# Row-shift transpose padded to 96 rows, its row DMA rewritten with a plain partition source, and a small Pool instruction ahead of the causal mask

A Trainium2 kernel in raw Bass, reviewed for correctness before it was run.

## The reference

~~~python
import numpy as np
import jax
import jax.numpy as jnp
def _softmax(x, axis=-1):
    return jax.nn.softmax(x, axis=axis)
def _gelu(x):
    return jax.nn.gelu(x, approximate=True)
def _silu(x):
    return jax.nn.silu(x)
def _sigmoid(x):
    return jax.nn.sigmoid(x)
def _layernorm(x, axis=-1, eps=1e-05):
    m = jnp.mean(x, axis=axis, keepdims=True)
    v = jnp.var(x, axis=axis, keepdims=True)
    return (x - m) / jnp.sqrt(v + eps)
def _scatter_add(tgt, idx, src, axis=0):
    return tgt.at[idx].add(src)
def _segment_sum(src, seg, n):
    return jax.ops.segment_sum(src, seg, n)
kernel_name = 'mk_macaron_d2_jaxref_r8_87f0fd'
def setup_inputs(seed: int=0):
    np.random.seed(seed)
    _w = jnp.asarray
    def _L0_attn_setup():
        import jax, jax.numpy as jnp
        import numpy as np
        import math
        D_MODEL = 128
        N_HEADS = 16
        HEAD_DIM = D_MODEL // N_HEADS
        BAND_RADIUS = 2
        BAND_VAL = 0.1
        def _band_mask(S, dtype):
            i = jnp.arange(S)
            band = (jnp.abs(i[:, None] - i[None, :]) <= BAND_RADIUS).astype(dtype) * BAND_VAL
            return band[None, None, :, :]
        key = jax.random.key(seed)
        ks = jax.random.split(key, 12)
        B, S = (4, 256)
        scale = 1.0 / math.sqrt(D_MODEL)
        inp = {'x': jax.random.normal(ks[0], (B, S, D_MODEL), dtype=jnp.float32), 'ocr_context': jax.random.normal(ks[1], (B, S, D_MODEL), dtype=jnp.float32), 'Wq': jax.random.normal(ks[2], (D_MODEL, D_MODEL), dtype=jnp.float32) * scale, 'bq': jnp.zeros((D_MODEL,), dtype=jnp.float32), 'Wk': jax.random.normal(ks[3], (D_MODEL, D_MODEL), dtype=jnp.float32) * scale, 'bk': jnp.zeros((D_MODEL,), dtype=jnp.float32), 'Wv': jax.random.normal(ks[4], (D_MODEL, D_MODEL), dtype=jnp.float32) * scale, 'bv': jnp.zeros((D_MODEL,), dtype=jnp.float32), 'Wo': jax.random.normal(ks[5], (D_MODEL, D_MODEL), dtype=jnp.float32) * scale, 'bo': jnp.zeros((D_MODEL,), dtype=jnp.float32), 'ocr_bias': jax.random.normal(ks[6], (D_MODEL,), dtype=jnp.float32)}
        return inp
    _L0_attn_in = _L0_attn_setup()
    def _L0_ffn_setup():
        import jax, jax.numpy as jnp
        import numpy as np
        D_MODEL = 128
        M = 64
        INNER = 16
        key = jax.random.key(seed)
        ks = jax.random.split(key, 9)
        def init(k, shape, fan_in):
            bound = 1.0 / np.sqrt(fan_in)
            return jax.random.uniform(k, shape, jnp.float32, -bound, bound)
        x = jax.random.normal(ks[0], (16, 512, D_MODEL), dtype=jnp.float32)
        Win = init(ks[1], (D_MODEL, M), D_MODEL)
        bin_ = init(ks[2], (M,), D_MODEL)
        W1 = init(ks[3], (M, INNER), 1)
        b1 = init(ks[4], (M, INNER), 1)
        W2 = init(ks[5], (M, INNER), INNER)
        b2 = init(ks[6], (M,), INNER)
        Wout = init(ks[7], (M, D_MODEL), M)
        bout = init(ks[8], (D_MODEL,), M)
        return {'x': x, 'Win': Win, 'bin_': bin_, 'W1': W1, 'b1': b1, 'W2': W2, 'b2': b2, 'Wout': Wout, 'bout': bout}
    _L0_ffn_in = _L0_ffn_setup()
    def _L1_attn_setup():
        import jax, jax.numpy as jnp
        import numpy as np
        from math import sqrt
        N_HEAD = 16
        W_SCALE = 0.02
        def _reference_tuple_inner(x, W_dq, W_uq, W_dkv, W_uk, W_uv, W_o):
            B, T, C = x.shape
            nh = N_HEAD
            hs = C // nh
            n_kvl = W_dkv.shape[0]
            k_eff = (W_dq.T @ W_uq.T @ W_uk).reshape(nh, hs, n_kvl)
            v_eff = jnp.transpose((W_uv.T @ W_o.T).reshape(n_kvl, nh, hs), (1, 0, 2))
            c_kv = x @ W_dkv.T
            q = x @ W_dq.T @ W_uq.T
            q = q.reshape(B, T, nh, hs)
            q_lat = jnp.einsum('bqhd,hdl->bhql', q, k_eff)
            attn = jnp.einsum('bhql,bkl->bhqk', q_lat, c_kv) / sqrt(hs)
            causal = jnp.tril(jnp.ones((T, T), dtype=bool))
            attn = jnp.where(causal[None, None], attn, -jnp.inf)
            attn = jax.nn.softmax(attn, axis=-1)
            y_lat = jnp.einsum('bhqk,bkl->bhql', attn, c_kv)
            y = jnp.einsum('bhql,hld->bqhd', y_lat, v_eff).reshape(B, T, C)
            return (y, c_kv)
        key = jax.random.key(seed)
        ks = jax.random.split(key, 7)
        B, T, C = (2, 256, 128)
        QL, KVL = (64, 64)
        return {'x': jax.random.normal(ks[0], (B, T, C), dtype=jnp.float32), 'W_dq': jax.random.normal(ks[1], (QL, C), dtype=jnp.float32) * W_SCALE, 'W_uq': jax.random.normal(ks[2], (C, QL), dtype=jnp.float32) * W_SCALE, 'W_dkv': jax.random.normal(ks[3], (KVL, C), dtype=jnp.float32) * W_SCALE, 'W_uk': jax.random.normal(ks[4], (C, KVL), dtype=jnp.float32) * W_SCALE, 'W_uv': jax.random.normal(ks[5], (C, KVL), dtype=jnp.float32) * W_SCALE, 'W_o': jax.random.normal(ks[6], (C, C), dtype=jnp.float32) * W_SCALE}
    _L1_attn_in = _L1_attn_setup()
    def _L1_ffn_setup():
        import jax, jax.numpy as jnp
        import numpy as np
        BLOCK = 16
        _GRID = jnp.array([0.0, 0.5, 1.0, 1.5, 2.0, 3.0, 4.0, 6.0], dtype=jnp.float32)
        _MID = jnp.array([0.25, 0.75, 1.25, 1.75, 2.5, 3.5, 5.0], dtype=jnp.float32)
        def fp4_quant_dequant(x):
            shape = x.shape
            xb = x.reshape(shape[:-1] + (shape[-1] // BLOCK, BLOCK))
            scale = jnp.max(jnp.abs(xb), axis=-1, keepdims=True) / 6.0
            scale = jnp.maximum(scale, jnp.float32(1e-12))
            xn = xb / scale
            idx = jnp.searchsorted(_MID, jnp.abs(xn))
            q = _GRID[idx] * jnp.sign(xn) * scale
            return q.reshape(shape)
        def fp4_linear(x, w):
            xq = fp4_quant_dequant(x)
            wq = fp4_quant_dequant(w)
            return jnp.einsum('bsk,nk->bsn', xq, wq)
        key = jax.random.key(seed)
        k1, k2, k3, k4 = jax.random.split(key, 4)
        H, I = (128, 352)
        x = jax.random.normal(k1, (4, 512, H), dtype=jnp.float32)
        w_gate = jax.random.normal(k2, (I, H), dtype=jnp.float32) * 0.02
        w_up = jax.random.normal(k3, (I, H), dtype=jnp.float32) * 0.02
        w_down = jax.random.normal(k4, (H, I), dtype=jnp.float32) * 0.02
        return {'x': x, 'w_gate': w_gate, 'w_up': w_up, 'w_down': w_down}
    _L1_ffn_in = _L1_ffn_setup()
    _d = {'L0_attn_x': _L0_attn_in['x'], 'L0_attn_ocr_context': _L0_attn_in['ocr_context'], 'L0_attn_Wq': _L0_attn_in['Wq'], 'L0_attn_bq': _L0_attn_in['bq'], 'L0_attn_Wk': _L0_attn_in['Wk'], 'L0_attn_bk': _L0_attn_in['bk'], 'L0_attn_Wv': _L0_attn_in['Wv'], 'L0_attn_bv': _L0_attn_in['bv'], 'L0_attn_Wo': _L0_attn_in['Wo'], 'L0_attn_bo': _L0_attn_in['bo'], 'L0_attn_ocr_bias': _L0_attn_in['ocr_bias'], 'L0_ffn_Win': _L0_ffn_in['Win'], 'L0_ffn_bin_': _L0_ffn_in['bin_'], 'L0_ffn_W1': _L0_ffn_in['W1'], 'L0_ffn_b1': _L0_ffn_in['b1'], 'L0_ffn_W2': _L0_ffn_in['W2'], 'L0_ffn_b2': _L0_ffn_in['b2'], 'L0_ffn_Wout': _L0_ffn_in['Wout'], 'L0_ffn_bout': _L0_ffn_in['bout'], 'L1_attn_W_dq': _L1_attn_in['W_dq'], 'L1_attn_W_uq': _L1_attn_in['W_uq'], 'L1_attn_W_dkv': _L1_attn_in['W_dkv'], 'L1_attn_W_uk': _L1_attn_in['W_uk'], 'L1_attn_W_uv': _L1_attn_in['W_uv'], 'L1_attn_W_o': _L1_attn_in['W_o'], 'L1_ffn_w_gate': _L1_ffn_in['w_gate'], 'L1_ffn_w_up': _L1_ffn_in['w_up'], 'L1_ffn_w_down': _L1_ffn_in['w_down']}
    _x0 = _d['L0_attn_x']
    _d['L0_attn_x'] = jax.random.normal(jax.random.fold_in(jax.random.key(seed), 1), (8, 256, 128), dtype=_x0.dtype)
    del _x0
    return _d
def reference(L0_attn_x, L0_attn_ocr_context, L0_attn_Wq, L0_attn_bq, L0_attn_Wk, L0_attn_bk, L0_attn_Wv, L0_attn_bv, L0_attn_Wo, L0_attn_bo, L0_attn_ocr_bias, L0_ffn_Win, L0_ffn_bin_, L0_ffn_W1, L0_ffn_b1, L0_ffn_W2, L0_ffn_b2, L0_ffn_Wout, L0_ffn_bout, L1_attn_W_dq, L1_attn_W_uq, L1_attn_W_dkv, L1_attn_W_uk, L1_attn_W_uv, L1_attn_W_o, L1_ffn_w_gate, L1_ffn_w_up, L1_ffn_w_down):
    def _L0_attn_ref(x, ocr_context, Wq, bq, Wk, bk, Wv, bv, Wo, bo, ocr_bias):
        import jax, jax.numpy as jnp
        import numpy as np
        import math
        D_MODEL = 128
        N_HEADS = 16
        HEAD_DIM = D_MODEL // N_HEADS
        BAND_RADIUS = 2
        BAND_VAL = 0.1
        def _band_mask(S, dtype):
            i = jnp.arange(S)
            band = (jnp.abs(i[:, None] - i[None, :]) <= BAND_RADIUS).astype(dtype) * BAND_VAL
            return band[None, None, :, :]
        B, S, _ = x.shape
        q = x @ Wq.T + bq + ocr_bias
        k = x @ Wk.T + bk
        v = x @ Wv.T + bv
        q = q.reshape(B, S, N_HEADS, HEAD_DIM).transpose(0, 2, 1, 3)
        k = k.reshape(B, S, N_HEADS, HEAD_DIM).transpose(0, 2, 1, 3)
        v = v.reshape(B, S, N_HEADS, HEAD_DIM).transpose(0, 2, 1, 3)
        scores = jnp.einsum('bhsd,bhtd->bhst', q, k) / math.sqrt(HEAD_DIM)
        scores = scores + _band_mask(S, scores.dtype)
        attn = jax.nn.softmax(scores, axis=-1)
        out = jnp.einsum('bhst,bhtd->bhsd', attn, v)
        out = out.transpose(0, 2, 1, 3).reshape(B, S, D_MODEL)
        return out @ Wo.T + bo
    def _L0_ffn_ref(x, Win, bin_, W1, b1, W2, b2, Wout, bout):
        import jax, jax.numpy as jnp
        import numpy as np
        D_MODEL = 128
        M = 64
        INNER = 16
        s = jnp.einsum('btd,dm->btm', x, Win) + bin_
        h = jax.nn.relu(s[..., None] * W1 + b1)
        g = jnp.einsum('btmh,mh->btm', h, W2) + b2
        out = jnp.einsum('btm,md->btd', g, Wout) + bout
        return out
    def _L1_attn_ref(x, W_dq, W_uq, W_dkv, W_uk, W_uv, W_o):
        import jax, jax.numpy as jnp
        import numpy as np
        from math import sqrt
        N_HEAD = 16
        W_SCALE = 0.02
        def _reference_tuple_inner(x, W_dq, W_uq, W_dkv, W_uk, W_uv, W_o):
            B, T, C = x.shape
            nh = N_HEAD
            hs = C // nh
            n_kvl = W_dkv.shape[0]
            k_eff = (W_dq.T @ W_uq.T @ W_uk).reshape(nh, hs, n_kvl)
            v_eff = jnp.transpose((W_uv.T @ W_o.T).reshape(n_kvl, nh, hs), (1, 0, 2))
            c_kv = x @ W_dkv.T
            q = x @ W_dq.T @ W_uq.T
            q = q.reshape(B, T, nh, hs)
            q_lat = jnp.einsum('bqhd,hdl->bhql', q, k_eff)
            attn = jnp.einsum('bhql,bkl->bhqk', q_lat, c_kv) / sqrt(hs)
            causal = jnp.tril(jnp.ones((T, T), dtype=bool))
            attn = jnp.where(causal[None, None], attn, -jnp.inf)
            attn = jax.nn.softmax(attn, axis=-1)
            y_lat = jnp.einsum('bhqk,bkl->bhql', attn, c_kv)
            y = jnp.einsum('bhql,hld->bqhd', y_lat, v_eff).reshape(B, T, C)
            return (y, c_kv)
        return _reference_tuple_inner(x, W_dq, W_uq, W_dkv, W_uk, W_uv, W_o)[0]
    def _L1_ffn_ref(x, w_gate, w_up, w_down):
        import jax, jax.numpy as jnp
        import numpy as np
        BLOCK = 16
        _GRID = jnp.array([0.0, 0.5, 1.0, 1.5, 2.0, 3.0, 4.0, 6.0], dtype=jnp.float32)
        _MID = jnp.array([0.25, 0.75, 1.25, 1.75, 2.5, 3.5, 5.0], dtype=jnp.float32)
        def fp4_quant_dequant(x):
            shape = x.shape
            xb = x.reshape(shape[:-1] + (shape[-1] // BLOCK, BLOCK))
            scale = jnp.max(jnp.abs(xb), axis=-1, keepdims=True) / 6.0
            scale = jnp.maximum(scale, jnp.float32(1e-12))
            xn = xb / scale
            idx = jnp.searchsorted(_MID, jnp.abs(xn))
            q = _GRID[idx] * jnp.sign(xn) * scale
            return q.reshape(shape)
        def fp4_linear(x, w):
            xq = fp4_quant_dequant(x)
            wq = fp4_quant_dequant(w)
            return jnp.einsum('bsk,nk->bsn', xq, wq)
        gate = fp4_linear(x, w_gate)
        y = fp4_linear(x, w_up)
        h = jax.nn.silu(gate) * y
        return fp4_linear(h, w_down)
    x = L0_attn_x
    x = x + 0.5 * _L0_ffn_ref(_layernorm(x, axis=-1), L0_ffn_Win, L0_ffn_bin_, L0_ffn_W1, L0_ffn_b1, L0_ffn_W2, L0_ffn_b2, L0_ffn_Wout, L0_ffn_bout)
    x = x + _L0_attn_ref(_layernorm(x, axis=-1), L0_attn_ocr_context, L0_attn_Wq, L0_attn_bq, L0_attn_Wk, L0_attn_bk, L0_attn_Wv, L0_attn_bv, L0_attn_Wo, L0_attn_bo, L0_attn_ocr_bias)
    x = x + 0.5 * _L0_ffn_ref(_layernorm(x, axis=-1), L0_ffn_Win, L0_ffn_bin_, L0_ffn_W1, L0_ffn_b1, L0_ffn_W2, L0_ffn_b2, L0_ffn_Wout, L0_ffn_bout)
    x = x + 0.5 * _L1_ffn_ref(_layernorm(x, axis=-1), L1_ffn_w_gate, L1_ffn_w_up, L1_ffn_w_down)
    x = x + _L1_attn_ref(_layernorm(x, axis=-1), L1_attn_W_dq, L1_attn_W_uq, L1_attn_W_dkv, L1_attn_W_uk, L1_attn_W_uv, L1_attn_W_o)
    x = x + 0.5 * _L1_ffn_ref(_layernorm(x, axis=-1), L1_ffn_w_gate, L1_ffn_w_up, L1_ffn_w_down)
    return x
_drawn_inputs = setup_inputs
def setup_inputs(seed=0):
    import zlib
    import numpy as np
    out = dict(_drawn_inputs(seed))
    spreads = {'L0_attn_bq': (0.0, 0.585),
     'L0_attn_bk': (0.0, 0.8),
     'L0_attn_bv': (0.0, 0.1),
     'L0_attn_bo': (0.0, 0.1)}
    factors = {'L0_ffn_bin_': 8.0,
     'L1_attn_W_dq': 8.0,
     'L1_attn_W_uq': 8.0,
     'L1_attn_W_dkv': 8.0,
     'L1_attn_W_uk': 8.0,
     'L1_attn_W_uv': 8.0,
     'L1_attn_W_o': 8.0,
     'L1_ffn_w_gate': 5.845,
     'L1_ffn_w_up': 5.617,
     'L1_ffn_w_down': 5.64}
    for name, (base, spread) in spreads.items():
        noise = np.random.default_rng([zlib.crc32(name.encode()), seed]).standard_normal(out[name].shape)
        drawn = base * np.exp(spread * noise) if base else spread * noise
        out[name] = jnp.asarray(drawn.astype(out[name].dtype))
    for name, factor in factors.items():
        out[name] = (out[name] * factor).astype(out[name].dtype)
    return out
~~~

## The kernel before

This version passed the check below.

Parts that the change does not touch are left out, as marked.

~~~python
import numpy as np
import concourse.bass as bass
from concourse import mybir
from contextlib import ExitStack
B, S, D = 8, 256, 128
P = 128
H, HD = 16, 8
NT = B * S // P
M, INNER = 64, 16
KVL, QL = 64, 64
FI = 352
BLK = 16
NPART = 3
NQK = NPART * NPART * HD
NST = NQK + NPART
EPS = 1e-5
BAND = 2
BAND_UNIT = 10.0
QSCALE = BAND_UNIT / HD ** 0.5
HH = H // 2
HA = 9
HP = 11
NEG = -1e30
ROUND = 1.5 * 2.0 ** 22
EXP_BITS = 0x7F800000
TIE_DOWN = 1.0 - 2.0 ** -22
PACKED = [("bin2", 1), ("w1", INNER), ("b1", INNER), ("w2", INNER), ("b2", 1), ("win", M), ("wout", D), ("bout", D),
          ("wqT", D), ("wkT", D), ("wvT", D), ("woT", D), ("bq", 1), ("ocr", 1), ("bk", 1), ("bv", D), ("bo", D),
          ("wuk", KVL), ("wuv", KVL), ("lwoT", D), ("wdn", FI)]
PACKED64 = [("wdq", D), ("wuqT", D), ("wdkv", D)]
PK_FFN = sum(w for _, w in PACKED[:8])
def build(nc, A, out_d):
    f32, bf16, i32 = mybir.dt.float32, mybir.dt.bfloat16, mybir.dt.int32
    ALU, ACT, AX = mybir.AluOpType, mybir.ActivationFunctionType, mybir.AxisListType
    ctx = ExitStack()
    sems = {}
    def sem(name):
        if name not in sems:
            sems[name] = ctx.enter_context(nc.semaphore(name))
        return sems[name]
    with ctx:
        def sb(name, shape, dt=f32):
            return ctx.enter_context(nc.sbuf_tensor(name, shape, dt))
        psum = ctx.enter_context(nc.psum_tensor("psum", [P, 8, 512], f32))
        bank = [psum[:, i] for i in range(8)]
        x = sb("x", [P, NT, D])
        ident = sb("ident", [P, P])
        identb = sb("identb", [P, P], bf16)
        bandm = sb("bandm", [P, P + BAND], bf16)
        bandm2 = sb("bandm2", [P, P + BAND], bf16)
        maskqk = sb("maskqk", [P, P], bf16)
        mhalf = sb("mhalf", [P, 4])
        pk = sb("pk", [P, sum(w for _, w in PACKED)])
        pk64 = sb("pk64", [QL, sum(w for _, w in PACKED64)])
        def packed(tensor, layout, name):
            lo = sum(w for _, w in layout[:[k for k, _ in layout].index(name)])
            return tensor[:, lo:lo + dict(layout)[name]]
        bin2, w1, b1, w2, b2, win, wout, bout = (packed(pk, PACKED, k) for k in ("bin2", "w1", "b1", "w2", "b2", "win", "wout", "bout"))
        nb1 = sb("nb1", [P, INNER])
        w2b1 = sb("w2b1", [P, INNER])
        b2s = sb("b2s", [P, 1])
        b2e = sb("b2e", [P, 1])
        dw2 = sb("dw2", [P, HP, P])
        hbout = sb("hbout", [P, D])
        wqT, wkT, wvT, woT, bq, ocr, bk, bv, bo = (packed(pk, PACKED, k) for k in ("wqT", "wkT", "wvT", "woT", "bq", "ocr", "bk", "bv", "bo"))
        wuk, wuv, lwoT, wdn = (packed(pk, PACKED, k) for k in ("wuk", "wuv", "lwoT", "wdn"))
        wdq, wuqT, wdkv = (packed(pk64, PACKED64, k) for k in ("wdq", "wuqT", "wdkv"))
        bqs = sb("bqs", [D, 1])
        wq1 = sb("wq1", [D, D])
        wq1T = sb("wq1T", [D, D])
        keffT = sb("keffT", [KVL, D])
        veff = sb("veff", [KVL, D])
        wk1 = sb("wk1", [D, D])
        wv1 = sb("wv1", [D, D])
        wgn = sb("wgn", [P, 3, D])
        wun = sb("wun", [P, 3, D])
        wgT = sb("wgT", [D, FI])
        wuT = sb("wuT", [D, FI])
        wdT = sb("wdT", [P, 3, D])
        def two(name, shape, dt=f32):
            return [sb(f"{name}{i}", shape, dt) for i in range(2)]
        stat = two("stat", [P, 4, 6])
        mv = two("mv", [P, 4, 2])
        carrier = sb("carrier", [P, 1])
        veps = two("veps", [P, 4])
        rstd = two("rstd", [P, 4])
        xn = two("xn", [P, 4, D])
        xT = two("xT", [D, 512])
        s_sb = two("s_sb", [P, 256])
        h_sb = two("h_sb", [P, INNER, 256])
        g_sb = two("g_sb", [P, 256])
        hv = two("hv", [P, 256])
        hsum = two("hsum", [P, 256])
        qk_f = [two("q_f", [D, 2, S]), two("k_f", [D, 2, S])]
        qk_r = [sb("q_r", [D, 2, S]), sb("k_r", [D, 2, S])]
        parts = [[sb(f"{t}_parts{i}", [D, 2, NPART, S], bf16) for i in range(4)] for t in "qk"]
        q_dram = nc.dram_tensor("q_dram", (2, B, NPART, NPART, HD, H, S), bf16).ap()
        k_dram = nc.dram_tensor("k_dram", (2, B, NPART, HD, H, S), bf16).ap()
        v_all = sb("v_all", [P, NT, H, HD])
        v_b = two("v_b", [P, 2, H, 32])
        qst = [sb(f"qst{i}", [NST, HH, S], bf16) for i in range(4)]
        kst = [sb(f"kst{i}", [NST, HH, S], bf16) for i in range(4)]
        nm3 = two("nm3", [P, HH, 3])
        nm = two("nm", [P, HH, 2])
        nmr = sb("nmr", [P, HH * 2])
        zero = sb("zero", [P, NPART, HH * 2])
        nmb = sb("nmb", [P, NPART, HH * 2], bf16)
        nmp = two("nmp", [P, NPART, 2 * HH])
        nmT = two("nmT", [NPART * 2 * HH, P], bf16)
        pexp = [h_sb[0][:, 4 * i:4 * i + 4].rearrange("p (e a) c -> p e (a c)", e=2) for i in range(4)]
        ou = two("ou", [P, 2, 2, P])
        rsum = sb("rsum", [P, 2, HH, 1])
        o_sb = two("o_sb", [P, 2, H, HD])
        oT = sb("oT", [D, 2, P])
        def quant_buffers(tag, width):
            return {k: sb(f"{tag}_{k}", [P, width]) for k in "vptq"} | \
                   {k: sb(f"{tag}_{k}", [P, width // BLK]) for k in ("am", "sc0", "sc1", "rr", "rs")}
        hbuf = quant_buffers("hb", 2 * FI)
        xbuf = quant_buffers("xb", 2 * D)
        fx_q = two("fx_q", [P, 2 * D])
        band_f = xbuf["v"][:, 0:P + 2 * BAND]
        mask_f, mask_f2 = (xbuf["t"][:, i * P:(i + 1) * P] for i in range(2))
        fxT = two("fxT", [D, 2 * P])
        sg = sb("sg", [P, 2, FI])
        hh = sb("hh", [P, 2, FI])
        hq = two("hq", [P, 2, FI])
        hT = [parts[i][3][:].rearrange("p e k t -> p (e k t)").bitcast(f32).rearrange("p (c t) -> p c t", c=3) for i in range(2)]
        block = ctx.enter_context(nc.Block())
        def wait(eng, name, value):
            if isinstance(value, int) and value <= 0:
                return
            eng.wait_ge(sem(name), value)
        def step(eng, which, ph, k):
# ... lines 134 to 144 left out
        def ln_stats(dve, nu, par, lo, nt, ready):
# ... lines 146 to 155 left out
            dve.wait_ge(sem("ln_mv"), nu + 1)
            nc.vector.tensor_scalar(veps[par][:, 0:nt], mv[par][:, 0:nt, 1], EPS, None, ALU.add).then_inc(sem("ln_veps"), 1)
        def ln_norm(dve, nu, par, lo, nt, readers):
            dve.wait_ge(sem("ln_rstd"), nu + 1)
# ... lines 160 to 165 left out
        def ln_pool(pool, nu, par, nt):
            pool.wait_ge(sem("ln_veps"), nu + 1)
            nc.gpsimd.tensor_tensor(rstd[par][:, 0:nt], veps[par][:, 0:nt], mhalf[:, 0:nt], ALU.pow).then_inc(sem("ln_rstd"), 1)
        def xT_pe(pe, nu, tu, par):
            pe.wait_ge(sem("ln_xn"), nu + 1)
            wait(pe, "xT_copied", tu)
            for t in range(4):
                last = nc.tensor.transpose(bank[0][:, t * P:(t + 1) * P], xn[par][:, t], ident[:])
            last.then_inc(sem("xT_ps"), 1)
        def xT_act(act, tu, par, reader, count):
            act.wait_ge(sem("xT_ps"), tu + 1)
            wait(act, reader, count)
            nc.scalar.activation(xT[par][:], bank[0], ACT.Copy).then_inc(sem("xT_copied"), 1)
        def bias_pool(pool, lo, nt, bias, ready, value, done):
            pool.wait_ge(sem(ready), value)
            nc.gpsimd.tensor_tensor(tiles(lo, nt), tiles(lo, nt), bias[:].unsqueeze(1).to_broadcast([P, nt, D]), ALU.add).then_inc(sem(done), 1)
        G_FIRST = 3
        def ffn_phase(inst, nu0, tu0, x_ready, entry, quantise={}):
# ... lines 184 to 189 left out
            def pe_g(pe, u, par, js):
                if js[0] == 0:
                    wait(pe, "f_g", u - 1)
                for j in js:
# ... lines 194 to 197 left out
                    else:
                        pe.wait_ge(sem("f_sum"), (u + 1) * (INNER - HP))
                    last = nc.tensor.matmul(bank[2 + par][:, 0:256], dw2[:, j] if j < HP else ident[:],
                                            h_sb[par][:, j] if j < HP else hsum[par][:], start=(j == 0), stop=(j == HP))
                if js[-1] == HP:
# ... lines 203 to 222 left out
            def act_body(act, k, par, there):
# ... lines 224 to 233 left out
                if there(1):
                    u = k - 1
                    act.wait_ge(sem("f_gps"), u + 1)
                    wait(act, "f_ops", u - 1)
                    nc.scalar.activation(g_sb[1 - par][:], bank[3 - par][:, 0:256], ACT.Copy).then_inc(sem("f_g"), 1)
            def dve_hidden(dve, u, par):
                ns = INNER - HP
# ... lines 241 to 244 left out
                for i in range(ns):
# ... lines 246 to 254 left out
                    if i == 0:
                        ins = nc.vector.tensor_scalar(hsum[par][:], hv[i % 2][:], w2[:, j:j + 1], b2e[:, 0:1], ALU.mult, ALU.add)
                    else:
                        dve.wait_ge(sem("f_sum"), u * ns + i)
                        ins = nc.vector.scalar_tensor_tensor(hsum[par][:], hv[i % 2][:], w2[:, j:j + 1], hsum[par][:], ALU.mult, ALU.add)
                    ins.then_inc(sem("f_sum"), 1)
            def dve_body(dve, k, par, there):
# ... lines 262 to 268 left out
                if there(2):
# ... lines 270 to 272 left out
                    xs = tiles(4 * (u - f0), 4).rearrange("p (a t) d -> p a (t d)", a=2)
                    nc.vector.scalar_tensor_tensor(xs, psum[:, 4 + 2 * par:6 + 2 * par, 0:2 * P], 0.5, xs, ALU.mult, ALU.add).then_inc(sem("f_x"), 1)
            def pool_body(pool, k, par, there):
                if there(0):
# ... lines 277 to 282 left out
        NSAVE = 16 * 2 * (NPART + 1)
        def proj_phase(inst, nu0, tu0, x_ready, entry, prepare):
# ... lines 285 to 296 left out
            def act_first(act, u, par, which, tag):
# ... lines 298 to 302 left out
                if not l0:
                    how = dict(func=ACT.Copy)
                elif which == 0:
                    how = dict(func=ACT.Identity, bias=bqs[:, 0:1], scale=QSCALE)
# ... lines 307 to 310 left out
            def act_second(act, u, par, which, tag):
                act.wait_ge(sem(f"p_{tag}r"), u + 1)
                nc.scalar.activation(parts[which][u % 4][:, :, 1], qk_r[which][:], ACT.Copy).then_inc(sem(f"p_{tag}2"), 1)
            def split_first(eng, ops, u, par, which, tag):
                eng.wait_ge(sem(f"p_{tag}f"), u + 1)
# ... lines 316 to 320 left out
            def sp_save(sp, u, par):
                sp.wait_ge(sem("p_qparts"), u + 1)
                sp.wait_ge(sem("p_kparts"), u + 1)
                for e in range(2):
                    el = bass.ds(2 * (u - p0) + e, 1)
                    for j in range(NPART):
                        sp.dma_start(q_dram[inst, el, :, j].rearrange("a i d h t -> (a d h) i t"), parts[0][u % 4][:, e]).then_inc(sem(f"p_dram{u % 4}"), 16)
                    sp.dma_start(k_dram[inst, el].rearrange("a j d h t -> (a d h) j t"), parts[1][u % 4][:, e]).then_inc(sem(f"p_dram{u % 4}"), 16)
            def dve_v(dve, u, par):
                dve.wait_ge(sem("p_vps"), u + 1)
                for t in range(4):
                    dst = v_all[:, bass.ds(4 * (u - p0) + t, 1)].rearrange("p a h d -> p (a h) d")
                    src = bank[1][:, t * P:(t + 1) * P].rearrange("p (h d) -> p h d", h=H)
                    if l0:
                        last = nc.vector.tensor_tensor(dst, src, bv[:].rearrange("p (h d) -> p h d", h=H), ALU.add)
                    else:
                        last = nc.vector.tensor_copy(dst, src)
# ... lines 338 to 366 left out
            def pool_body(pool, k, par, there):
                if there(2):
                    split_second(pool, nc.gpsimd, k - 2, par, 0, "q")
                if there(0):
                    ln_pool(pool, k + (nu0 - p0), par, 4)
                if there(1):
                    split_first(pool, nc.gpsimd, k - 1, 1 - par, 0, "q")
                if l0 and there(0):
                    bias_pool(pool, 4 * (k - p0), 4, bo, "ln_xn", k + (nu0 - p0) + 1, "p_xb")
# ... lines 376 to 379 left out
        PR = HH // 2
        GR = HH // 4
        NSTACK = 16 * (1 + NPART)
        NROW = 16
        def attn_phase(inst):
            l0 = inst == 0
            q0 = 4 * inst
            b0 = 8 * inst
            masked, qm = inst == 1, q0
            def heads(slot):
                return HH * (slot % 2)
            def sp_stack(sp, qd, slot):
                bpar = slot // 2
                el = bass.ds(2 * (qd - q0) + bpar, 1)
                wait(sp, "a_t", PR * 4 * qd + PR * (slot - 3))
                hs = slice(heads(slot), heads(slot) + HH)
                sp.dma_start(qst[slot][0:NQK], q_dram[inst, el, :, :, :, hs].rearrange("a i j d h t -> (a i j d) h t")).then_inc(sem(f"a_stack{slot}"), 16)
                for i in range(NPART):
                    r = slice(i * NPART * HD, (i + 1) * NPART * HD)
                    sp.dma_start(kst[slot][r], k_dram[inst, el, :, :, hs].rearrange("a j d h t -> (a j d) h t")).then_inc(sem(f"a_stack{slot}"), 16)
            def pool_vb(pool, qd, bpar):
                wait(pool, "a_pv", GR * 4 * qd + GR * (2 * bpar - 2))
                nc.gpsimd.tensor_copy(v_b[bpar][:, :, :, 0:HD], v_all[:, bass.ds(4 * (qd - q0) + 2 * bpar, 2)]).then_inc(sem("a_vb"), 1)
            def sp_rows(sp, qd, slot):
                sp.wait_ge(sem("a_nTc"), 4 * qd + (slot + 1))
                sp.dma_start(qst[slot][NQK:NST].rearrange("i h (t q) -> i (h t) q", q=P),
                             nmT[slot % 2][:].rearrange_multi_partition("(i r) q -> i r q", i=NPART).to_physical()).then_inc(sem(f"a_row{slot}"), 16)
            def pe_scores(pe, qd, slot, p):
                if p == 0:
                    pe.wait_ge(sem(f"a_stack{slot}"), NSTACK * (qd + 1))
                for e in range(2):
                    h = 2 * p + e
                    wait(pe, "a_max", HH * 4 * qd + (HH * slot + h - 1))
                    ps = bank[e]
                    q, k = qst[slot][0:NQK, h], kst[slot][0:NQK, h]
                    if l0:
                        nc.tensor.matmul(ps[:, 0:S], q[:, 0:P], k[:, 0:S], start=True, stop=True)
                        last = nc.tensor.matmul(ps[:, S:2 * S], q[:, P:S], k[:, 0:S], start=True, stop=True)
                    else:
                        nc.tensor.matmul(ps[:, 0:P], q[:, 0:P], k[:, 0:P], start=True, stop=False)
                        nc.tensor.matmul(ps[:, 0:P], identb[:], maskqk[:], start=False, stop=True)
                        nc.tensor.matmul(ps[:, P:2 * P], q[:, P:S], k[:, 0:P], start=True, stop=True)
                        nc.tensor.matmul(ps[:, 2 * P:3 * P], q[:, P:S], k[:, P:S], start=True, stop=False)
                        last = nc.tensor.matmul(ps[:, 2 * P:3 * P], identb[:], maskqk[:], start=False, stop=True)
                    last.then_inc(sem("a_s"), 1)
            def pe_shifted(pe, qd, slot, p):
                if p == 0:
                    pe.wait_ge(sem(f"a_row{slot}"), NROW * (qd + 1))
                wait(pe, "a_exp", PR * 4 * qd + (PR * slot + p - 1))
                for e in range(2):
                    h = 2 * p + e
# ... lines 431 to 454 left out
                    v = v_b[bpar][:, :, heads(slot) + 4 * g + c]
                    nc.tensor.matmul(out[c], v[:, 0], pexp[2 * g + c // 2][:, c % 2, 0:S], start=True, stop=False)
                for c in range(4):
                    v = v_b[bpar][:, :, heads(slot) + 4 * g + c]
                    if l0:
                        last = nc.tensor.matmul(out[c], v[:, 1], pexp[2 * g + c // 2][:, c % 2, S:2 * S], start=False, stop=True)
                    else:
                        last = nc.tensor.matmul(out[c][:, P:S], v[:, 1], pexp[2 * g + c // 2][:, c % 2, S:S + P], start=False, stop=True)
                last.then_inc(sem("a_pv"), 1)
            def pe_ouT(pe, qd, slot):
                pe.wait_ge(sem("a_ou"), 4 * qd + (slot + 1))
                wait(pe, "a_o", 4 * qd + slot)
                if l0:
                    wait(pe, "a_y", 2 * qd + slot // 2)
                for g in range(2):
                    for qt in range(2):
                        last = nc.tensor.transpose(bank[3][:, (2 * qt + g) * P:(2 * qt + g + 1) * P], ou[slot % 2][:, g, qt], ident[:])
                last.then_inc(sem("a_ouT"), 1)
            def pe_maxT(pe, qd, slot):
                pe.wait_ge(sem("a_nmp"), 4 * qd + (slot + 1))
                wait(pe, "a_nTc", 4 * qd + slot)
                wait(pe, "a_o", 4 * qd + (slot - 2))
                if l0 and slot % 2 == 0:
                    wait(pe, "a_y", 2 * qd + (slot // 2) - 1)
                nc.tensor.transpose(bank[3][0:NPART * 2 * HH, 0:P], nmp[slot % 2][:].rearrange("p i r -> p (i r)"), ident[:]).then_inc(sem("a_nT"), 1)
            def pe_oT(pe, qd, bpar):
                pe.wait_ge(sem("a_o"), 4 * qd + (2 * bpar + 2))
                for qt in range(2):
                    last = nc.tensor.transpose(bank[3][:, qt * P:(qt + 1) * P], o_sb[bpar][:, qt].rearrange("p h d -> p (h d)"), ident[:])
                last.then_inc(sem("a_oT"), 1)
            def pe_y(pe, qd, bpar):
                pe.wait_ge(sem("a_oTc"), 2 * qd + (bpar + 1))
                for qt in range(2):
                    last = nc.tensor.matmul(bank[3][:, qt * P:(qt + 1) * P], oT[:, qt], woT[:], start=True, stop=True)
                last.then_inc(sem("a_yps"), 1)
            def act_exp(act, qd, slot, p):
                act.wait_ge(sem("a_t"), PR * 4 * qd + (PR * slot + p + 1))
                wait(act, "a_pv", GR * 4 * qd + (GR * (slot - 1) + p // 2 + 1))
                w = 2 * S if l0 else S + P
                scale = 1.0 / BAND_UNIT if l0 else 1.0 / HD ** 0.5
                nc.scalar.activation(pexp[p][:, :, 0:w], psum[:, 4 + 2 * (p % 2):6 + 2 * (p % 2), 0:w], ACT.Exp, scale=scale).then_inc(sem("a_exp"), 1)
            def pool_mask(pool, qd, slot, p):
                pool.wait_ge(sem("a_exp"), PR * 4 * qd + (PR * slot + p + 1))
                if not l0:
                    diag = pexp[p].rearrange("p e (t c) -> p e t c", t=2)[:, :, :, 0:P]
                    ins = nc.gpsimd.affine_select(out=diag, in_=diag, compare_op=ALU.is_ge, fill=0.0, base=0,
                                                  pattern=[[0, 2], [0, 2], [1, P]], channel_multiplier=-1)
                ins.then_inc(sem("a_msk"), 1)
            def act_maxT(act, qd, slot):
                act.wait_ge(sem("a_nT"), 4 * qd + (slot + 1))
                wait(act, f"a_row{(slot - 2) % 4}", NROW * (qd + (1 if slot >= 2 else 0)))
                nc.scalar.activation(nmT[slot % 2][:], bank[3][0:NPART * 2 * HH, 0:P], ACT.Copy).then_inc(sem("a_nTc"), 1)
            def act_ou(act, qd, slot):
                act.wait_ge(sem("a_pv"), GR * 4 * qd + GR * (slot + 1))
                wait(act, "a_ouT", 4 * qd + (slot - 1))
                nc.scalar.activation(ou[slot % 2][:].rearrange("p g t q -> p (g t q)"), bank[2], ACT.Copy).then_inc(sem("a_ou"), 1)
            def act_oT(act, qd, bpar):
                act.wait_ge(sem("a_oT"), 2 * qd + (bpar + 1))
                wait(act, "a_yps", 2 * qd + bpar)
                nc.scalar.activation(oT[:].rearrange("d t q -> d (t q)"), bank[3][:, 0:2 * P], ACT.Copy).then_inc(sem("a_oTc"), 1)
            def dve_max(dve, qd, slot, p):
                if l0 and p == 0:
                    wait(dve, "a_n2", 4 * qd + (slot - 1))
                for e in range(2):
                    h = 2 * p + e
                    dve.wait_ge(sem("a_s"), HH * 4 * qd + (HH * slot + h + 1))
                    if l0:
                        nc.vector.tensor_reduce(nm[slot % 2][:, h], bank[e].rearrange("p (t k) -> p t k", t=2), AX.X, ALU.max,
                                                negate=True).then_inc(sem("a_max"), 1)
                    else:
                        nc.vector.tensor_reduce(nm3[slot % 2][:, h], bank[e][:, 0:3 * P].rearrange("p (t k) -> p t k", t=3), AX.X, ALU.max,
                                                negate=True).then_inc(sem("a_max"), 1)
            def dve_causal(dve, qd, slot):
                dve.wait_ge(sem("a_max"), HH * 4 * qd + HH * (slot + 1))
                wait(dve, "a_n2", 4 * qd + (slot - 1))
                nc.vector.tensor_copy(nm[slot % 2][:, :, 0], nm3[slot % 2][:, :, 0])
                nc.vector.tensor_tensor(nm[slot % 2][:, :, 1], nm3[slot % 2][:, :, 1], nm3[slot % 2][:, :, 2], ALU.min).then_inc(sem("a_nm"), 1)
            def pool_split(pool, qd, slot):
                u = 4 * qd + slot
                if l0:
                    pool.wait_ge(sem("a_max"), HH * 4 * qd + HH * (slot + 1))
                else:
                    pool.wait_ge(sem("a_nm"), u - (4 * q0 - 1))
                g, m = nc.gpsimd, nm[slot % 2][:].rearrange("p h t -> p (h t)")
                g.tensor_tensor(nmb[:, 0], m, zero[:, 0], ALU.add).then_inc(sem("a_n1"), 1)
                pool.wait_ge(sem("a_n1"), u + 1)
                g.tensor_tensor(nmr[:], m, nmb[:, 0], ALU.subtract).then_inc(sem("a_n2"), 1)
                pool.wait_ge(sem("a_n2"), u + 1)
                g.tensor_tensor(nmb[:, 1], nmr[:], zero[:, 0], ALU.add).then_inc(sem("a_n3"), 1)
                pool.wait_ge(sem("a_n3"), u + 1)
                g.tensor_tensor(nmb[:, 2], nmr[:], nmb[:, 1], ALU.subtract).then_inc(sem("a_n4"), 1)
                pool.wait_ge(sem("a_n4"), u + 1)
                wait(pool, "a_nT", u - 1)
                g.tensor_tensor(nmp[slot % 2][:], nmb[:], zero[:], ALU.add).then_inc(sem("a_nmp"), 1)
            def dve_norm(dve, qd, slot):
                u = 4 * qd + slot
                dve.wait_ge(sem("a_ouT"), 4 * qd + (slot + 1))
                wait(dve, "a_o", u)
                ps = bank[3].rearrange("p (t h r) -> p t h r", t=2, h=HH)
                nc.vector.reciprocal(rsum[:], ps[:, :, :, HD:HD + 1]).then_inc(sem("a_rs"), 1)
                dve.wait_ge(sem("a_rs"), u + 1)
                if slot % 2 == 0:
                    if l0:
                        wait(dve, "a_oT", 2 * qd + slot // 2 - 1)
                    else:
                        wait(dve, "a_x", 2 * (qd - q0) + slot // 2 - 1)
                nc.vector.tensor_tensor(o_sb[slot // 2][:, :, heads(slot):heads(slot) + HH], ps[:, :, :, 0:HD],
                                        rsum[:].to_broadcast([P, 2, HH, HD]), ALU.mult).then_inc(sem("a_o"), 1)
            def dve_y(dve, qd, bpar):
                dve.wait_ge(sem("a_yps"), 2 * qd + (bpar + 1))
                xs = tiles(4 * (qd - q0) + 2 * bpar, 2)
                nc.vector.tensor_tensor(xs, bank[3][:, 0:2 * P].rearrange("p (t d) -> p t d", t=2), xs, ALU.add).then_inc(sem("a_y"), 1)
            def pool_x(pool, qd, bpar):
                pool.wait_ge(sem("a_o"), 4 * qd + (2 * bpar + 2))
                xs = tiles(4 * (qd - q0) + 2 * bpar, 2)
                nc.gpsimd.tensor_tensor(xs, xs, o_sb[bpar][:].rearrange("p t h d -> p t (h d)"), ALU.add).then_inc(sem("a_x"), 1)
            def neighbour(qd, slot, by):
                return (qd + (slot + by) // 4, (slot + by) % 4)
            def unit(eng, which, qd, slot, has_prev, has_prev2, has_1, has_2, has_3):
# ... lines 574 to 596 left out
                if which == "pe":
# ... lines 598 to 612 left out
                    if has_prev:
                        if has_1:
                            eng.wait_ge(sem("a_nTc"), 4 * n1[0] + (n1[1] + 1))
                        pe_ouT(eng, *prev)
                    pe_shifted(eng, qd, slot, 3)
# ... lines 618 to 712 left out
        STEPS = 8
        def quant_step(dve, n, src, width, bf, tag, count, par):
# ... lines 715 to 737 left out
            else:
                ins = nc.vector.tensor_tensor(t, p, v, ALU.add)
            ins.then_inc(sem(f"{tag}{n}"), 1)
        def quant_v_pool(pool, src, width, bf, tag, count):
            nb = width // BLK
            pool.wait_ge(sem(f"{tag}3"), count)
            nc.gpsimd.tensor_tensor(bf["v"][:, 0:width].rearrange("p (b k) -> p b k", k=BLK), src.rearrange("p (b k) -> p b k", k=BLK),
                                    bf["rs"][:, 0:nb].unsqueeze(2).to_broadcast([P, nb, BLK]), ALU.mult).then_inc(sem(f"{tag}4"), 1)
        def quant_pool(pool, dst, width, bf, tag, count, par, readers):
            nb = width // BLK
            p, t, q = (bf[k][:, 0:width] for k in "ptq")
            pool.wait_ge(sem(f"{tag}7"), count)
            nc.gpsimd.tensor_tensor(q, t, p, ALU.subtract).then_inc(sem(f"{tag}8"), 1)
            pool.wait_ge(sem(f"{tag}8"), count)
            for name, v in readers:
                wait(pool, name, v)
            nc.gpsimd.tensor_tensor(dst.rearrange("p (b k) -> p b k", k=BLK), q.rearrange("p (b k) -> p b k", k=BLK),
                                    bf[f"sc{par}"][:, 0:nb].unsqueeze(2).to_broadcast([P, nb, BLK]), ALU.mult).then_inc(sem(f"{tag}s"), 1)
        KB = (P, P, FI - 2 * P)
        def fp4_phase(inst, nu0, x_ready, entry):
            d0 = 8 * inst
            def pe_f(pe, u, par):
                pe.wait_ge(sem("xqs"), u + 1)
                wait(pe, "d_xT", u)
                for t in range(2):
                    last = nc.tensor.transpose(bank[0][:, t * P:(t + 1) * P], fx_q[par][:, t * D:(t + 1) * D], ident[:])
                last.then_inc(sem("d_xTps"), 1)
                pe.wait_ge(sem("d_xT"), u + 1)
# ... lines 766 to 770 left out
            def pe_o(pe, u, par):
                pe.wait_ge(sem("hqs"), u + NW + 1)
                for c in range(3):
                    for t in range(2):
                        out = bank[5 + c // 2][0:KB[c], (c % 2) * 2 * P + t * P:(c % 2) * 2 * P + (t + 1) * P]
                        last = nc.tensor.transpose(out, hq[par][:, t, c * P:c * P + KB[c]], ident[:])
                last.then_inc(sem("d_hTps"), 1)
                pe.wait_ge(sem("d_hT"), u + 1)
# ... lines 779 to 784 left out
            def act_f(act, u, par):
                act.wait_ge(sem("d_xTps"), u + 1)
                wait(act, "d_ups", 2 * u - 2)
                nc.scalar.activation(fxT[par][:], bank[0][:, 0:2 * P], ACT.Copy).then_inc(sem("d_xT"), 1)
                for t in range(2):
                    act.wait_ge(sem("d_gps"), 2 * u + (t + 1))
                    wait(act, "d_h", 2 * u + t - 1)
                    nc.scalar.activation(sg[:, t], bank[1 + t][:, 0:FI], ACT.Silu).then_inc(sem("d_sg"), 1)
            def act_o(act, u, par):
                act.wait_ge(sem("d_hTps"), u + 1)
                nc.scalar.activation(hT[par][:, 0:2].rearrange("p c t -> p (c t)"), bank[5], ACT.Copy)
                nc.scalar.activation(hT[par][0:KB[2], 2], bank[6][0:KB[2], 0:2 * P], ACT.Copy).then_inc(sem("d_hT"), 1)
            def dve_body(dve, k, par, there):
                nu = k + (nu0 - d0)
# ... lines 799 to 821 left out
                if there(4):
                    u = k - 4
                    dve.wait_ge(sem("d_ops"), u + 1)
                    nc.vector.scalar_tensor_tensor(tiles(2 * (u - d0), 2), bank[7][:, 0:2 * P].rearrange("p (t d) -> p t d", t=2), 0.5,
                                                   tiles(2 * (u - d0), 2), ALU.mult, ALU.add).then_inc(sem("d_x"), 1)
            def pool_body(pool, k, par, there):
                if there(1):
# ... lines 829 to 848 left out
        NW = 3
# ... lines 850 to 863 left out
        def act_prepared(act, n):
# ... lines 865 to 867 left out
            dst = products[n][0]
            nc.scalar.activation(dst[:], bank[6 + n % 2][0:dst.shape[0], 0:D], ACT.Copy).then_inc(sem("c_pc"), 1)
        weights = ((wgn[:].rearrange("p c k -> p (c k)"), 3 * D), (wun[:].rearrange("p c k -> p (c k)"), 3 * D), (wdn[:], FI))
        def weight_step(dve, c, n):
# ... lines 872 to 879 left out
        def pe_transpose(pe, n):
# ... lines 881 to 884 left out
            for b in range(3):
                if c < 2:
                    last = nc.tensor.transpose(out[:, b * P:b * P + KB[b]], (wgn, wun)[c][0:KB[b], b], ident[0:KB[b], 0:KB[b]])
                else:
                    last = nc.tensor.transpose(out[0:KB[b], b * P:(b + 1) * P], wdn[:, b * P:b * P + KB[b]], ident[:])
            last.then_inc(sem("c_pe"), 1)
        def act_transposed(act, n):
            c = n - len(products)
            ps = bank[6 + n % 2]
            if c < 2:
                nc.scalar.activation((wgT, wuT)[c][:], ps[:, 0:FI], ACT.Copy).then_inc(sem("c_pc"), 1)
            else:
                nc.scalar.activation(wdT[:, 0:2].rearrange("p c d -> p (c d)"), ps[:, 0:2 * D], ACT.Copy)
                nc.scalar.activation(wdT[0:KB[2], 2], ps[0:KB[2], 2 * D:3 * D], ACT.Copy).then_inc(sem("c_pc"), 1)
        def ffn_constants(eng, which):
            if which == "dve":
# ... lines 901 to 905 left out
                for j in range(HP):
                    v.tensor_scalar(dw2[:, j], ident[:], w2[:, j:j + 1], None, ALU.mult)
                eng.wait_ge(sem("c_v"), 1)
                v.tensor_reduce(b2s[:], w2b1[:, HA:INNER], AX.X, ALU.add).then_inc(sem("c_v"), 1)
                eng.wait_ge(sem("c_v"), 2)
                v.tensor_tensor(b2e[:], b2[:], b2s[:], ALU.add).then_inc(sem("c_small"), 1)
            if which == "dve" or which == "pe":
                eng.wait_ge(sem("c_small"), 1)
        def constants(eng, which, stage):
            g = nc.gpsimd
            if which != "pool":
                return
# ... lines 918 to 934 left out
            if stage == 2:
                g.memset(zero[:], 0.0)
                for i in range(2):
                    g.memset(v_b[i][:, :, :, HD:HD + 1], 1.0)
                    g.memset(v_b[i][:, :, :, HD + 1:], 0.0)
                    g.memset(nmp[i][:], 0.0)
        def biases(eng, which):
            if which != "sp":
                eng.wait_ge(sem("in_w"), NLOAD)
            if which == "dve":
                eng.wait_ge(sem("c_b"), 3)
                eng.wait_ge(sem("c_m"), 3)
                nc.vector.tensor_copy(identb[:], ident[:])
                nc.vector.tensor_copy(maskqk[:], mask_f[:])
                nc.vector.tensor_copy(bandm[:], band_f[:, BAND:P + 2 * BAND])
                nc.vector.tensor_copy(bandm2[:], band_f[:, 0:P + BAND]).then_inc(sem("c_masks"), 1)
                nc.vector.tensor_tensor(bqs[:], bq[:], ocr[:], ALU.add).then_inc(sem("c_q"), 1)
                eng.wait_ge(sem("c_q"), 1)
                nc.vector.tensor_scalar(bqs[:], bqs[:], QSCALE, None, ALU.mult).then_inc(sem("c_q"), 1)
# ... lines 954 to 965 left out
        ffn_b = ffn_phase(1, 8, 8, lambda t: ("a_y", 2 * (t + 1)),
                          {("pe", 0): [("a_max", HH * 16)],
                           ("pe", 1): [("a_y", 8), ("a_exp", PR * 16)]})
        fp4_a = fp4_phase(0, 12, lambda t: ("f_x", 5) if early(t, 2) else ("f_x", 8),
# ... lines 970 to 976 left out
        fp4_b = fp4_phase(1, 24, lambda t: ("a_x", t + 1) if early(t, 2) else ("a_x", 8),
                          {("pe", 2): [("a_max", HH * 32), ("a_o", 32)],
                           ("act", 3): [("p_dram3", 2 * NSAVE)]})
        def program(eng, which):
# ... lines 981 to 1049 left out
        NLOAD = 16 * (2 + 4)
        @block.gpsimd
        def _(pool):
            g = nc.gpsimd
            g.memset(ident[:], 0.0).then_inc(sem("c_z"), 1)
            pool.wait_ge(sem("c_z"), 1)
            g.affine_select(out=ident[:], in_=ident[:], compare_op=ALU.not_equal, fill=1.0, base=0,
                            pattern=[[-1, P]], channel_multiplier=1).then_inc(sem("c_id"), 1)
            g.memset(mhalf[:], -0.5).then_inc(sem("c_z"), 1)
            g.memset(wgn[:, 2], 0.0).then_inc(sem("c_wz"), 1)
            g.memset(wun[:, 2], 0.0).then_inc(sem("c_wz"), 1)
# ... lines 1061 to 1069 left out
        def _(act):
            act.wait_ge(sem("in_f"), 16)
            nc.scalar.activation(hbout[:], bout[:], ACT.Copy, scale=0.5).then_inc(sem("c_hb"), 1)
            program(act, "act")
        @block.tensor
# ... lines 1075 to 1078 left out
def pack(inputs):
    def two(a):
        return np.concatenate([a, a], axis=0)
    def by_width(a):
# ... lines 1083 to 1095 left out
def kernel(**inputs):
# ... lines 1097 to 1102 left out
    A = {k: nc.dram_tensor(f"in_{k}", a.shape, mybir.dt.from_np(a.dtype), kind="ExternalInput").ap() for k, a in host.items()}
    out_d = nc.dram_tensor("out_x", (B, S, D), mybir.dt.float32, kind="ExternalOutput").ap()
# ... lines 1105 to 1107 left out
~~~

## The change

The negated row maxima of the attention scores are split into three bf16 parts, transposed through PSUM bank 3, copied to `nmT` and sent by DMA into the last three rows of `qst`. The change pads the transpose from 48 to 96 columns, with zeros in the padding, so that it fills whole 32-partition groups. The row DMA now reads a plain `[48, 128]` partition slice, so its source takes its partitions from the leading dimension alone. In the causal layer a small `gate` add on Pool follows the `a_exp` wait, so that an ordinary instruction stands between the wait and the in-place `affine_select`.

~~~diff
--- before.py
+++ after.py
@@ -49,8 +49,9 @@
         bandm = sb("bandm", [P, P + BAND], bf16)
         bandm2 = sb("bandm2", [P, P + BAND], bf16)
         maskqk = sb("maskqk", [P, P], bf16)
         mhalf = sb("mhalf", [P, 4])
+        gate = sb("gate", [P, 1])
         pk = sb("pk", [P, sum(w for _, w in PACKED)])
         pk64 = sb("pk64", [QL, sum(w for _, w in PACKED64)])
         def packed(tensor, layout, name):
             lo = sum(w for _, w in layout[:[k for k, _ in layout].index(name)])
@@ -104,10 +105,10 @@
         nm = two("nm", [P, HH, 2])
         nmr = sb("nmr", [P, HH * 2])
         zero = sb("zero", [P, NPART, HH * 2])
         nmb = sb("nmb", [P, NPART, HH * 2], bf16)
-        nmp = two("nmp", [P, NPART, 2 * HH])
-        nmT = two("nmT", [NPART * 2 * HH, P], bf16)
+        nmp = two("nmp", [P, 2 * NPART, 2 * HH])
+        nmT = two("nmT", [NPART * 32, P], bf16)
         pexp = [h_sb[0][:, 4 * i:4 * i + 4].rearrange("p (e a) c -> p e (a c)", e=2) for i in range(4)]
         ou = two("ou", [P, 2, 2, P])
         rsum = sb("rsum", [P, 2, HH, 1])
         o_sb = two("o_sb", [P, 2, H, HD])
@@ -402,9 +403,9 @@
                 nc.gpsimd.tensor_copy(v_b[bpar][:, :, :, 0:HD], v_all[:, bass.ds(4 * (qd - q0) + 2 * bpar, 2)]).then_inc(sem("a_vb"), 1)
             def sp_rows(sp, qd, slot):
                 sp.wait_ge(sem("a_nTc"), 4 * qd + (slot + 1))
                 sp.dma_start(qst[slot][NQK:NST].rearrange("i h (t q) -> i (h t) q", q=P),
-                             nmT[slot % 2][:].rearrange_multi_partition("(i r) q -> i r q", i=NPART).to_physical()).then_inc(sem(f"a_row{slot}"), 16)
+                             nmT[slot % 2][0:NPART * 2 * HH]).then_inc(sem(f"a_row{slot}"), 16)
             def pe_scores(pe, qd, slot, p):
                 if p == 0:
                     pe.wait_ge(sem(f"a_stack{slot}"), NSTACK * (qd + 1))
                 for e in range(2):
@@ -475,9 +476,9 @@
                 wait(pe, "a_nTc", 4 * qd + slot)
                 wait(pe, "a_o", 4 * qd + (slot - 2))
                 if l0 and slot % 2 == 0:
                     wait(pe, "a_y", 2 * qd + (slot // 2) - 1)
-                nc.tensor.transpose(bank[3][0:NPART * 2 * HH, 0:P], nmp[slot % 2][:].rearrange("p i r -> p (i r)"), ident[:]).then_inc(sem("a_nT"), 1)
+                nc.tensor.transpose(bank[3][0:NPART * 32, 0:P], nmp[slot % 2][:].rearrange("p i r -> p (i r)"), ident[:]).then_inc(sem("a_nT"), 1)
             def pe_oT(pe, qd, bpar):
                 pe.wait_ge(sem("a_o"), 4 * qd + (2 * bpar + 2))
                 for qt in range(2):
                     last = nc.tensor.transpose(bank[3][:, qt * P:(qt + 1) * P], o_sb[bpar][:, qt].rearrange("p h d -> p (h d)"), ident[:])
@@ -494,17 +495,18 @@
                 scale = 1.0 / BAND_UNIT if l0 else 1.0 / HD ** 0.5
                 nc.scalar.activation(pexp[p][:, :, 0:w], psum[:, 4 + 2 * (p % 2):6 + 2 * (p % 2), 0:w], ACT.Exp, scale=scale).then_inc(sem("a_exp"), 1)
             def pool_mask(pool, qd, slot, p):
                 pool.wait_ge(sem("a_exp"), PR * 4 * qd + (PR * slot + p + 1))
+                nc.gpsimd.tensor_tensor(gate[:], mhalf[:, 0:1], mhalf[:, 0:1], ALU.add)
                 if not l0:
                     diag = pexp[p].rearrange("p e (t c) -> p e t c", t=2)[:, :, :, 0:P]
                     ins = nc.gpsimd.affine_select(out=diag, in_=diag, compare_op=ALU.is_ge, fill=0.0, base=0,
                                                   pattern=[[0, 2], [0, 2], [1, P]], channel_multiplier=-1)
                 ins.then_inc(sem("a_msk"), 1)
             def act_maxT(act, qd, slot):
                 act.wait_ge(sem("a_nT"), 4 * qd + (slot + 1))
                 wait(act, f"a_row{(slot - 2) % 4}", NROW * (qd + (1 if slot >= 2 else 0)))
-                nc.scalar.activation(nmT[slot % 2][:], bank[3][0:NPART * 2 * HH, 0:P], ACT.Copy).then_inc(sem("a_nTc"), 1)
+                nc.scalar.activation(nmT[slot % 2][:], bank[3][0:NPART * 32, 0:P], ACT.Copy).then_inc(sem("a_nTc"), 1)
             def act_ou(act, qd, slot):
                 act.wait_ge(sem("a_pv"), GR * 4 * qd + GR * (slot + 1))
                 wait(act, "a_ouT", 4 * qd + (slot - 1))
                 nc.scalar.activation(ou[slot % 2][:].rearrange("p g t q -> p (g t q)"), bank[2], ACT.Copy).then_inc(sem("a_ou"), 1)
@@ -544,9 +546,9 @@
                 pool.wait_ge(sem("a_n3"), u + 1)
                 g.tensor_tensor(nmb[:, 2], nmr[:], nmb[:, 1], ALU.subtract).then_inc(sem("a_n4"), 1)
                 pool.wait_ge(sem("a_n4"), u + 1)
                 wait(pool, "a_nT", u - 1)
-                g.tensor_tensor(nmp[slot % 2][:], nmb[:], zero[:], ALU.add).then_inc(sem("a_nmp"), 1)
+                g.tensor_tensor(nmp[slot % 2][:, 0:NPART], nmb[:], zero[:], ALU.add).then_inc(sem("a_nmp"), 1)
             def dve_norm(dve, qd, slot):
                 u = 4 * qd + slot
                 dve.wait_ge(sem("a_ouT"), 4 * qd + (slot + 1))
                 wait(dve, "a_o", u)
~~~

## The check

The check is the build for the chip, then a run in the instruction-level simulator with its race detector on. The run must end, and the outputs must be finite and agree with the reference within bounds. The ways it can end:

A. it passes
B. a data race: two accesses to the same memory (SBUF, PSUM or DRAM) that nothing orders, a PSUM bank conflict among them
C. a semaphore race: a wait that different increments can meet, or an increment or clear that is not ordered with a wait and can change what the wait sees
D. deadlock or hang: instructions wait on each other for ever, whether the build finds the cycle, the simulator stops, or the run times out
E. NaN or inf turns up in an output or on the way
F. wrong values: finite, but they differ from the reference by more than the check allows
G. a read of memory that was never written or still holds another tile's data, or an access out of bounds
H. the build refuses the kernel: no space, an operand or instruction that the hardware rules do not allow, or a check of the builder such as low-precision accumulation
I. the chip stops the program with an error

## The review, before the run

**Row DMA (least trusted).** The destination `qst[slot][NQK:NST].rearrange("i h (t q) -> i (h t) q", q=P)` has shape [3, 16, 128]. The source was split to the same shape and is now `nmT[slot % 2][0:NPART * 2 * HH]`, shape [48, 128].

Both sides hold 6144 bf16 elements. Walked in order, source row i·16 + h·2 + t meets destination (i, h·2 + t). `nm` is `[P, HH, 2]` flattened as `(h t)`, and the part index is outermost in `nmp`, so the values land correctly.

The open question is whether the builder wants equal shapes or only equal counts. The Trainium skill's DMA page derives the engine count from each side's own slowest dimension and reports copies whose two sides are split differently. That favours acceptance. The old version's effort to match shapes is the argument against. There is still one DMA per slot, adding 16, against `NROW = 16`.

**`gate`.** Every `pool_mask` call writes the same [P, 1] buffer with no increment of its own, and nothing reads it.
- Calls p and p+1 of one slot have no semaphore chain between them. `act_exp` waits on `a_t` and on the previous slot's `a_pv`, not on this slot's `a_msk`.
- This is therefore write-after-write on one engine, in program order. Each Pool core rewrites its own partitions, so the overlap is not the cross-core hazard of the Trainium skill's GPSIMD page.
- A detector that demanded a semaphore even here would flag it. The shown code carefully waits on same-engine read-after-write, but it offers no clear unsynchronised SBUF precedent for this case.
- `mhalf` is set at start-up and already read by `ln_pool` long before attention 1.
- The `a_msk` increment stays on the `affine_select`, so counts are unchanged. `ins` is unbound for `l0` both before and after, so the l0 instance cannot call this helper.

**`nmp` padding.** The buffer is now 6 × 16 = 96 columns. `pool_split` writes `[:, 0:NPART]`, the first 48, and its three operands all have shape [P, 3, 16].
- Columns 48–95 are covered by `g.memset(nmp[i][:], 0.0)` in constants stage 2, which takes the whole buffer. No NaN reaches the transpose.
- That memset has no increment, but later Pool completions, `a_nmp` among them, cover it. The `zero` and `v_b` memsets already rely on the same thing.

**Bank 3.** The transpose now writes partitions 0–95 of columns 0–127, where it wrote 0–47.
- Other users of the bank (`pe_ouT`, `pe_oT`, `pe_y`) span all 128 partitions and overlap these columns. The existing waits on `a_nTc`, `a_o` and `a_y` therefore already had to order them.
- No partial accumulation is left open in bank 3: transposes and `pe_y` are complete groups. The wider bit clear in a third quadrant harms nothing.
- ACT reads exactly the 96 rows that were written, so there is no unwritten PSUM read.

**`nmT`.** It is now [96, 128], and the copy shapes agree. Reuse is still held by `wait(act, f"a_row{(slot - 2) % 4}", ...)`, because the DMA reads rows 0–47 of the same ACT instruction's output. Rows 48–95 have no reader.

**Operand legality.** The stationary operand has 96 columns, the output starts at partition 0 and has 128 fp32 columns, within one bank. The `gate` add uses SBUF only, as Pool requires.

**SBUF space.** Summing the declarations gives about 211,300 bytes per partition before the change, about 211,600 with 32-byte rounding. The change adds 384 for the two `nmp` buffers and up to 32 for `gate`; `nmT` costs the same per partition. About 212,030 fits in about 208 KiB, about 212,800. It is tight, with under 1 KiB spare.

**Deadlock and numerics.** No wait, threshold or increment changes. Rows 0–47 carry the same values as before, so the shifted scores are identical.

Chances: A 62%, B 14%, C 1%, D 1%, E 1%, F 3%, G 2%, H 15%, I 1%.

Forecast: A.

## The result

The version failed with a data race.

~~~text
RaceCondition: Single-core race (core 0)
WRITE(gate) without proper synchronization with prior op WRITE(gate) which is Pool instruction #236, but this WRITE is only synchronized with Pool instructions through #234.
Prior Instruction I-972 :  PL TensorTensor wait:S[a_exp]>=65 out=[dt.float32@gate_set:[[1, 128], [1, 1]]] in=[dt.float32@mhalf_set:[[4, 128], [1, 1]], dt.float32@mhalf_set:[[4, 128], [1, 1]]] op=AluOpType.add 
Current Instruction I-977 :  PL TensorTensor wait:S[a_exp]>=66 out=[dt.float32@gate_set:[[1, 128], [1, 1]]] in=[dt.float32@mhalf_set:[[4, 128], [1, 1]], dt.float32@mhalf_set:[[4, 128], [1, 1]]] op=AluOpType.add 
~~~

## The repair

A later version passed the same check. Against the failing version:

~~~diff
--- before.py
+++ after.py
@@ -44,19 +44,19 @@
         psum = ctx.enter_context(nc.psum_tensor("psum", [P, 8, 512], f32))
         bank = [psum[:, i] for i in range(8)]
         x = sb("x", [P, NT, D])
         ident = sb("ident", [P, P])
         identb = sb("identb", [P, P], bf16)
         bandm = sb("bandm", [P, P + BAND], bf16)
         bandm2 = sb("bandm2", [P, P + BAND], bf16)
         maskqk = sb("maskqk", [P, P], bf16)
         mhalf = sb("mhalf", [P, 4])
-        gate = sb("gate", [P, 1])
+        gate = sb("gate", [P, 16])
         pk = sb("pk", [P, sum(w for _, w in PACKED)])
         pk64 = sb("pk64", [QL, sum(w for _, w in PACKED64)])
         def packed(tensor, layout, name):
             lo = sum(w for _, w in layout[:[k for k, _ in layout].index(name)])
             return tensor[:, lo:lo + dict(layout)[name]]
         bin2, w1, b1, w2, b2, win, wout, bout = (packed(pk, PACKED, k) for k in ("bin2", "w1", "b1", "w2", "b2", "win", "wout", "bout"))
         nb1 = sb("nb1", [P, INNER])
         w2b1 = sb("w2b1", [P, INNER])
         b2s = sb("b2s", [P, 1])
@@ -490,19 +490,19 @@
                 last.then_inc(sem("a_yps"), 1)
             def act_exp(act, qd, slot, p):
                 act.wait_ge(sem("a_t"), PR * 4 * qd + (PR * slot + p + 1))
                 wait(act, "a_pv", GR * 4 * qd + (GR * (slot - 1) + p // 2 + 1))
                 w = 2 * S if l0 else S + P
                 scale = 1.0 / BAND_UNIT if l0 else 1.0 / HD ** 0.5
                 nc.scalar.activation(pexp[p][:, :, 0:w], psum[:, 4 + 2 * (p % 2):6 + 2 * (p % 2), 0:w], ACT.Exp, scale=scale).then_inc(sem("a_exp"), 1)
             def pool_mask(pool, qd, slot, p):
                 pool.wait_ge(sem("a_exp"), PR * 4 * qd + (PR * slot + p + 1))
-                nc.gpsimd.tensor_tensor(gate[:], mhalf[:, 0:1], mhalf[:, 0:1], ALU.add)
+                nc.gpsimd.tensor_tensor(gate[:, PR * slot + p:PR * slot + p + 1], mhalf[:, 0:1], mhalf[:, 0:1], ALU.add)
                 if not l0:
                     diag = pexp[p].rearrange("p e (t c) -> p e t c", t=2)[:, :, :, 0:P]
                     ins = nc.gpsimd.affine_select(out=diag, in_=diag, compare_op=ALU.is_ge, fill=0.0, base=0,
                                                   pattern=[[0, 2], [0, 2], [1, P]], channel_multiplier=-1)
                 ins.then_inc(sem("a_msk"), 1)
             def act_maxT(act, qd, slot):
                 act.wait_ge(sem("a_nT"), 4 * qd + (slot + 1))
                 wait(act, f"a_row{(slot - 2) % 4}", NROW * (qd + (1 if slot >= 2 else 0)))
                 nc.scalar.activation(nmT[slot % 2][:], bank[3][0:NPART * 32, 0:P], ACT.Copy).then_inc(sem("a_nTc"), 1)
~~~

## Which parts matter

Each of these was run through the same check:

- only the part of the repair at lines 53 to 53 (from `gate = sb("gate", [P, 1])`) of the failing version: was refused by the build ("AssertionError: tensor_tensor free size mismatch: AP[0] has 16 elements per partition, AP[1] has 1 elements per partition /   line 1003, in attention: at["quad"](eng, which, n, beside) /   line 687, in quad: unit(eng, which, q0, slot, slot > 0, slot > 1, True, True, True)")
- only the part of the repair at lines 499 to 499 (from `nc.gpsimd.tensor_tensor(gate[:], mhalf[:, 0:1], mhalf[:, 0:1], ALU.add`) of the failing version: was refused by the build ("IndexError: slice (Some(1), Some(2), None) for dimension 1 is out of range [0, 1] for [128, 1] /   line 1003, in attention: at["quad"](eng, which, n, beside) /   line 687, in quad: unit(eng, which, q0, slot, slot > 0, slot > 1, True, True, True)")

## Why

**The line.** `nc.gpsimd.tensor_tensor(gate[:], mhalf[:, 0:1], mhalf[:, 0:1], ALU.add)` writes the same `[P, 1]` buffer on every call of `pool_mask`. It carries no increment of its own. The only increment in the call, `a_msk`, sits on the `affine_select` that follows.

**Which calls collide.** Both instructions in the message wait on `a_exp`, at 65 and at 66. The wait value is `PR * 4 * qd + (PR * slot + p + 1)` with `PR = HH // 2 = 4`. The causal layer is `inst == 1`, so `q0 = 4`. With `qd = 4`, the first term is 64. So 65 is slot 0, p 0, and 66 is slot 0, p 1. These are the first two calls of the causal layer.

**Why nothing orders them.** The second call's only wait is on ACT's 66th `a_exp`. That exponential waits for two things:

- `a_t` at 66, which comes from PE. The visible waits of `pe_shifted` there, on `a_row0` and on `a_exp` at 64, involve no mask of this layer.
- `a_pv` at `GR * 4 * qd + (GR * (slot - 1) + p // 2 + 1)` = 32 − 2 + 0 + 1 = 31. Layer 0 issues 32 of these increments, so this one predates every `gate` write.

Neither carries the first call's completion. The detector therefore knows Pool only "through #234", while the earlier write is #236. It does not take program order on Pool as ordering two writes of the same bytes.

**The repair.** `gate` becomes `[P, 16]`, and each call writes column `PR * slot + p`. Slots 0–3 and p 0–3 give columns 0–15, so the 16 calls of one `qd` touch disjoint bytes.

A column comes round again only in the next `qd`. Column 0 is next written after `a_exp` 81. That exponential waits for `a_pv` ≥ 40 − 2 + 1 = 39, the first PV group of slot 3 in the preceding `qd`. A later Pool increment can carry the old write there, `a_msk` or those of `pool_split` among them; any PE wait on `a_msk` lies in lines left out. The passing run shows that the reuse is ordered.

This cures the race as the detector defines it: unordered writes no longer overlap. It adds no wait between neighbouring calls.

**The parts.** The two edited lines are one edit. With only the wider allocation, the build refuses 16 elements against 1. With only the column index, it refuses the slice of a one-column buffer. Neither run reached the race check, so they show that the halves need each other and nothing more.

**Not involved.** The repair leaves the padded `nmp` and `nmT`, the 96-row transpose, the ACT copy and the plain-slice row DMA untouched, and the repaired version passed. They are legal and correct under this check.

**Not settled.** Four columns indexed by p alone may be enough, since `act_exp` of the next slot waits on the `a_pv` of the group that reads the same `pexp` (not run). Giving the `gate` add its own increment, with a Pool wait before the next one, should also work (not run). Whether the add serves any purpose was not tested.

## On a chip

Harm on a chip is unlikely, and here the checker appears to be the only one to object: every call writes the same value, −0.5 + −0.5, to the same bytes, and no line shown reads `gate`. The Trainium skill's GPSIMD page says each Pool core serves its own 16 partitions and starts the next instruction after finishing its share, so the cross-core staleness it warns of does not arise between these two writes. This rests on the code and that page; no run on a chip is shown.

## The review in hindsight

The review found the place and the mechanism, gave B 14%, and forecast A. It stated the decisive fact: "Calls p and p+1 of one slot have no semaphore chain between them."

The weighing went wrong over what came next: "This is therefore write-after-write on one engine, in program order. Each Pool core rewrites its own partitions, so the overlap is not the cross-core hazard". That holds for the chip, but the check is a race detector. The review did add "A detector that demanded a semaphore even here would flag it", yet without evidence it leaned to a detector that accepts program order on one engine.

The visible code pointed the other way. `dve_norm` has `wait(dve, "a_o", u)` before it rewrites `rsum`, so the Vector engine waits on its own earlier read before a same-engine overwrite. `dve_hidden` and `pool_split` wait on their own engine's semaphores between dependent steps. The review noted that it had found no unsynchronised precedent, and that absence should have counted for more.

Substituting `qd = 4` would have shown that the `a_pv` wait is 31, met inside layer 0, so that wait cannot carry the first `gate` write; how the detector treats program order on Pool would still have been open.

Its clearance of the DMA, the padding, bank 3 and SBUF space was right. Its open question about the DMA's unequal shapes, which bears on the 15% for H, is settled: the repaired version, with the same DMA, was accepted.

## What to carry to other kernels

When a change adds a small scratch write, ask which increment announces its completion and which wait carries that to the next write of the same bytes. A buffer that nothing reads can still race with itself, and this detector does not accept program order on Pool as ordering two such writes. Put numbers into the waits for the first two calls of the phase, where the usual reuse wait may be met by an earlier phase. Giving each call its own column until a real semaphore chain closes was enough for this check.
